# Prologue of the recommender kernel: first-tile gather, field shuffle and first DNN layer pipelined by batch and spread over more engines

A Trainium2 kernel in raw Bass, reviewed for correctness before it was run.

## The reference

~~~python
import numpy as np
import jax
import jax.numpy as jnp
def _softmax(x, axis=-1):
    return jax.nn.softmax(x, axis=axis)
def _gelu(x):
    return jax.nn.gelu(x, approximate=True)
def _silu(x):
    return jax.nn.silu(x)
def _sigmoid(x):
    return jax.nn.sigmoid(x)
def _layernorm(x, axis=-1, eps=1e-05):
    m = jnp.mean(x, axis=axis, keepdims=True)
    v = jnp.var(x, axis=axis, keepdims=True)
    return (x - m) / jnp.sqrt(v + eps)
def _scatter_add(tgt, idx, src, axis=0):
    return tgt.at[idx].add(src)
def _segment_sum(src, seg, n):
    return jax.ops.segment_sum(src, seg, n)
kernel_name = 'mk_rec_standalone_d1_rec_r8_1d18ba'
def setup_inputs(seed: int=0):
    np.random.seed(seed)
    _w = jnp.asarray
    def _rec_inputs():
        import jax
        import jax.numpy as jnp
        _rk = jax.random.key(seed)
        r_X = jax.random.randint(jax.random.fold_in(_rk, 1), (2048, 39), 0, 1000, jnp.int32)
        return r_X
    r_X = _rec_inputs()
    def _L0_rec_setup():
        import jax, jax.numpy as jnp
        import numpy as np
        NUM_FIELDS = 39
        VOCAB_PER_FIELD = 1000
        EMB = 64
        HEADS = 2
        LAYERS = 3
        BATCH = 2048
        FLAT = NUM_FIELDS * EMB
        def _mhsa(x, Wq, Wk, Wv, Wr):
            B, n, D = x.shape
            dh = D // HEADS
            q = (x @ Wq).reshape(B, n, HEADS, dh)
            k = (x @ Wk).reshape(B, n, HEADS, dh)
            v = (x @ Wv).reshape(B, n, HEADS, dh)
            scores = jnp.einsum('bihd,bjhd->bhij', q, k)
            attn = jax.nn.softmax(scores, axis=-1)
            out = jnp.einsum('bhij,bjhd->bihd', attn, v).reshape(B, n, D)
            out = out + x @ Wr
            return jax.nn.relu(out)
        key = jax.random.key(seed)
        ks = jax.random.split(key, 12)
        X = jax.random.randint(ks[0], (BATCH, NUM_FIELDS), 0, VOCAB_PER_FIELD, dtype=jnp.int64 if jax.config.jax_enable_x64 else jnp.int32)
        emb_table = jax.random.normal(ks[1], (NUM_FIELDS * VOCAB_PER_FIELD, EMB), jnp.float32) * 0.05
        WQ = jax.random.normal(ks[2], (LAYERS, EMB, EMB), jnp.float32) * 0.05
        WK = jax.random.normal(ks[3], (LAYERS, EMB, EMB), jnp.float32) * 0.05
        WV = jax.random.normal(ks[4], (LAYERS, EMB, EMB), jnp.float32) * 0.05
        WR = jax.random.normal(ks[5], (LAYERS, EMB, EMB), jnp.float32) * 0.05
        W1 = jax.random.normal(ks[6], (FLAT, 512), jnp.float32) * 0.02
        b1 = jnp.zeros((512,), jnp.float32)
        W2 = jax.random.normal(ks[7], (512, 256), jnp.float32) * 0.02
        b2 = jnp.zeros((256,), jnp.float32)
        W3 = jax.random.normal(ks[8], (256, 1), jnp.float32) * 0.02
        b3 = jnp.zeros((1,), jnp.float32)
        Wlin = jax.random.normal(ks[9], (FLAT, 1), jnp.float32) * 0.02
        return {'X': X, 'emb_table': emb_table, 'WQ': WQ, 'WK': WK, 'WV': WV, 'WR': WR, 'W1': W1, 'b1': b1, 'W2': W2, 'b2': b2, 'W3': W3, 'b3': b3, 'Wlin': Wlin}
    _L0_rec_all = _L0_rec_setup()
    _L0_rec_in = {k: v for k, v in _L0_rec_all.items() if k in ('emb_table', 'WQ', 'WK', 'WV', 'WR', 'W1', 'b1', 'W2', 'b2', 'W3', 'b3', 'Wlin')}
    del _L0_rec_all
    return {'r_X': r_X, 'L0_rec_emb_table': _L0_rec_in['emb_table'], 'L0_rec_WQ': _L0_rec_in['WQ'], 'L0_rec_WK': _L0_rec_in['WK'], 'L0_rec_WV': _L0_rec_in['WV'], 'L0_rec_WR': _L0_rec_in['WR'], 'L0_rec_W1': _L0_rec_in['W1'], 'L0_rec_b1': _L0_rec_in['b1'], 'L0_rec_W2': _L0_rec_in['W2'], 'L0_rec_b2': _L0_rec_in['b2'], 'L0_rec_W3': _L0_rec_in['W3'], 'L0_rec_b3': _L0_rec_in['b3'], 'L0_rec_Wlin': _L0_rec_in['Wlin']}
def reference(r_X, L0_rec_emb_table, L0_rec_WQ, L0_rec_WK, L0_rec_WV, L0_rec_WR, L0_rec_W1, L0_rec_b1, L0_rec_W2, L0_rec_b2, L0_rec_W3, L0_rec_b3, L0_rec_Wlin):
    import jax
    import jax.numpy as jnp
    def _L0_rec_ref(X, emb_table, WQ, WK, WV, WR, W1, b1, W2, b2, W3, b3, Wlin):
        import jax, jax.numpy as jnp
        import numpy as np
        NUM_FIELDS = 39
        VOCAB_PER_FIELD = 1000
        EMB = 64
        HEADS = 2
        LAYERS = 3
        BATCH = 2048
        FLAT = NUM_FIELDS * EMB
        def _mhsa(x, Wq, Wk, Wv, Wr):
            B, n, D = x.shape
            dh = D // HEADS
            q = (x @ Wq).reshape(B, n, HEADS, dh)
            k = (x @ Wk).reshape(B, n, HEADS, dh)
            v = (x @ Wv).reshape(B, n, HEADS, dh)
            scores = jnp.einsum('bihd,bjhd->bhij', q, k)
            attn = jax.nn.softmax(scores, axis=-1)
            out = jnp.einsum('bhij,bjhd->bihd', attn, v).reshape(B, n, D)
            out = out + x @ Wr
            return jax.nn.relu(out)
        offsets = jnp.arange(NUM_FIELDS, dtype=X.dtype) * VOCAB_PER_FIELD
        embed_x = emb_table[X + offsets[None, :]]
        att = embed_x
        for i in range(LAYERS):
            att = _mhsa(att, WQ[i], WK[i], WV[i], WR[i])
        B = att.shape[0]
        att_output = jax.nn.relu(att.reshape(B, FLAT) @ Wlin)
        h = embed_x.reshape(B, FLAT)
        h = jax.nn.relu(h @ W1 + b1)
        h = jax.nn.relu(h @ W2 + b2)
        dnn_output = jax.nn.relu(h @ W3 + b3)
        return jax.nn.sigmoid(att_output + dnn_output)
    y = _L0_rec_ref(r_X, L0_rec_emb_table, L0_rec_WQ, L0_rec_WK, L0_rec_WV, L0_rec_WR, L0_rec_W1, L0_rec_b1, L0_rec_W2, L0_rec_b2, L0_rec_W3, L0_rec_b3, L0_rec_Wlin)
    return y
_drawn_inputs = setup_inputs
def setup_inputs(seed=0):
    import zlib
    import numpy as np
    out = dict(_drawn_inputs(seed))
    spreads = {'L0_rec_b1': (0.0, 0.8), 'L0_rec_b2': (0.0, 0.8)}
    factors = {'L0_rec_emb_table': 8.0,
     'L0_rec_WQ': 8.0,
     'L0_rec_WK': 8.0,
     'L0_rec_WV': 8.0,
     'L0_rec_WR': 8.0,
     'L0_rec_W1': 8.0,
     'L0_rec_W2': 8.0,
     'L0_rec_W3': 8.0,
     'L0_rec_Wlin': 8.0}
    for name, (base, spread) in spreads.items():
        noise = np.random.default_rng([zlib.crc32(name.encode()), seed]).standard_normal(out[name].shape)
        drawn = base * np.exp(spread * noise) if base else spread * noise
        out[name] = jnp.asarray(drawn.astype(out[name].dtype))
    for name, factor in factors.items():
        out[name] = (out[name] * factor).astype(out[name].dtype)
    return out
~~~

## The kernel before

This version passed the check below.

~~~python
from contextlib import ExitStack
import concourse.bass as bass
from concourse import mybir
F32 = mybir.dt.float32
F32R = mybir.dt.float32r
BF16 = mybir.dt.bfloat16
I32 = mybir.dt.int32
ALU = mybir.AluOpType
ACTF = mybir.ActivationFunctionType
AX = mybir.AxisListType
def autoint(nc, X, table, WQ, WK, WV, WR, W1, b1, W2, b2, W3, b3, Wlin, out):
    BATCH, F = X.shape
    VOCAB = table.shape[0] // F
    D = table.shape[1]
    L = WQ.shape[0]
    H = 2
    DH = D // H
    N1, N2 = W1.shape[1], W2.shape[1]
    TB = 128
    TILES = BATCH // TB
    NP = TB // 2
    UP = 4
    C = UP * F
    UL = NP // UP
    NU = L * UL
    SL = 8
    VS = 4
    GROUPS = NU // SL
    MID = GROUPS // 2
    XC = NP * F
    FC = (F + 1) // 2
    LASTW = (F - 2 * (FC - 1)) * D
    BK = 4
    NB = FC // BK
    HF = H * F
    FOLDS = (F - 1).bit_length()
    MR = 64 + 2 * UP
    KR = 64 + F
    W = 512
    KC = N1 // 128
    ctx = ExitStack()
    with ctx:
        def sb(name, shape, dt=F32):
            return ctx.enter_context(nc.sbuf_tensor(name, shape, dt))
        def bank(name):
            return ctx.enter_context(nc.psum_tensor(name, [128, W], F32))
        def sem(name):
            return ctx.enter_context(nc.semaphore(name))
        ident = sb("ident", [128, 128])
        ones = sb("ones", [128, 2, DH])
        ones_c = sb("ones_c", [128, 1])
        sel_f = sb("sel_f", [MR, UP, KR])
        sel = sb("sel", [MR, UP * KR], BF16)
        w_in = sb("w_in", [D, 2 * L, D])
        wT = sb("wT", [D, 2 * L, D])
        w_all = sb("w_all", [128, L, 4 * 128])
        w_hi = sb("w_hi", [128, GROUPS, 3 * 128], F32R)
        w_lo = sb("w_lo", [128, GROUPS, 3 * 128], F32R)
        w_v = sb("w_v", [128, GROUPS, D])
        w_y = sb("w_y", [128, 2, 2 * 128], F32R)
        w_r = sb("w_r", [128, 2, 128], F32R)
        w1 = sb("w1", [128, FC, N1])
        w2 = sb("w2", [128, KC, N2])
        b1_b = sb("b1_b", [128, N1])
        b2_b = sb("b2_b", [128, N2])
        w3_b = sb("w3_b", [128, N2])
        b3_b = sb("b3_b", [128, 1])
        wl_in = sb("wl_in", [F, 2, D])
        wl = sb("wl", [128, F])
        idx_in = sb("idx_in", [128, TILES, F], I32)
        f_off = sb("f_off", [128, F], I32)
        idx = sb("idx", [128, TILES * F], I32)
        idx_t = sb("idx_t", [128, F], I32)
        emb = sb("emb", [128, F * D])
        embT = sb("embT", [128, FC, TB])
        xs = sb("xs", [128, (L + 1) * XC])
        x_hi = sb("x_hi", [128, SL // 2, 2 * C], F32R)
        x_lo = sb("x_lo", [128, SL // 2, 2 * C], F32R)
        x_bd = sb("x_bd", [128, 2, UP, KR])
        yv = sb("yv", [128, VS, UP, HF + D])
        v_sb = sb("v_sb", [128, VS, UP, D])
        s_sb = sb("s_sb", [KR, 2, UP, HF])
        p_sb = sb("p_sb", [KR, 2, UP, H, F])
        mx = sb("mx", [HF, 2 * UP])
        m_parts = sb("m_parts", [MR, HF], BF16)
        m_rest = sb("m_rest", [2 * UP, HF])
        rden = sb("rden", [128, C])
        att = sb("att", [128, C])
        pre = sb("pre", [128, VS, C])
        prod = sb("prod", [128, NP, F])
        red = sb("red", [128, TILES * NP])
        h1 = sb("h1", [128, N1])
        h1T = sb("h1T", [128, KC, 128])
        h2 = sb("h2", [128, N2])
        h2w = sb("h2w", [128, N2])
        dnn = sb("dnn", [128, TILES])
        att_o = sb("att_o", [128, TILES])
        dnn_o = sb("dnn_o", [128, TILES])
        tot = sb("tot", [128, TILES])
        y_out = sb("y_out", [TILES, 128])
        Yb, Tb, Ob, Hb = (bank(n) for n in ("Yb", "Tb", "Ob", "Hb"))
        SV = [ctx.enter_context(nc.psum_tensor(n, [128, 2 * W], F32)) for n in ("SV0", "SV1")]
        PW = HF + D
        def sv_view(slot, rows, lo, hi):
            return SV[slot][rows, :].rearrange("q (b w) -> q b w", w=W)[:, :, 0:2 * PW].rearrange(
                "q b (p c) -> q b p c", c=PW)[:, :, :, lo:hi]
        def sv_at(slot, p, rows, lo, hi):
            at = (p // 2) * W + (p % 2) * PW
            return SV[slot][rows, at + lo:at + hi]
        ld_w = sem("ld_w")
        ld_i = sem("ld_i")
        ld_d = sem("ld_d")
        pre_pool = sem("pre_pool")
        pre_dve = sem("pre_dve")
        pre_pe = sem("pre_pe")
        weights_ready = sem("weights_ready")
        idx_ready = sem("idx_ready")
        gathered = sem("gathered")
        tr_ps = sem("tr_ps")
        embT_ready = sem("embT_ready")
        l1_ps = sem("l1_ps")
        h1_ready = sem("h1_ready")
        h1T_ps = sem("h1T_ps")
        h1T_ready = sem("h1T_ready")
        l2_ps = sem("l2_ps")
        shuffled = sem("shuffled")
        h2_ready = sem("h2_ready")
        h2w_ready = sem("h2w_ready")
        lin_free = sem("lin_free")
        idx_copied = sem("idx_copied")
        red_done = sem("red_done")
        red_last = sem("red_last")
        dchain = sem("dchain")
        pe_passed = sem("pe_passed")
        act_passed = sem("act_passed")
        pool_passed = sem("pool_passed")
        x_copied = sem("x_copied")
        xh_ready = sem("xh_ready")
        xl_ready = sem("xl_ready")
        w_ready = sem("w_ready")
        y_ps = sem("y_ps")
        y_ready = sem("y_ready")
        s_ps = sem("s_ps")
        s_ready = sem("s_ready")
        t_ps = sem("t_ps")
        m_ready = sem("m_ready")
        mt_ps = sem("mt_ps")
        split = sem("split")
        m_split = sem("m_split")
        e_ps = sem("e_ps")
        den_ps = sem("den_ps")
        p_ready = sem("p_ready")
        o_ps = sem("o_ps")
        rden_ready = sem("rden_ready")
        att_ready = sem("att_ready")
        pre_ready = sem("pre_ready")
        x_new = sem("x_new")
        fin_pe = sem("fin_pe")
        fin_dve = sem("fin_dve")
        fin_act = sem("fin_act")
        stored = sem("stored")
        LD_W = 16 * (2 + 2 * L + 2 * L + 2)
        LD_D = 16 * 7
        block = ctx.enter_context(nc.Block())
        def walk(eng, step, middle=None):
            def rest(tile, inner):
                if middle is None:
                    with eng.Fori(1, GROUPS - 1) as g:
                        for s in range(SL):
                            step(tile * GROUPS + g, g, s, 1, None, tile)
                else:
                    with eng.Fori(1, MID) as g:
                        for s in range(SL):
                            step(tile * GROUPS + g, g, s, 1, None, tile)
                    middle(tile)
                    with eng.Fori(MID, GROUPS - 1) as g:
                        for s in range(SL):
                            step(tile * GROUPS + g, g, s, 1, None, tile)
                for s in range(SL):
                    step(tile * GROUPS + (GROUPS - 1), GROUPS - 1, s, 1, s if inner else None, tile)
            for s in range(SL):
                step(0, 0, s, 0, None, 0)
            with eng.Fori(0, TILES - 1) as tile:
                rest(tile, True)
                for s in range(SL):
                    step((tile + 1) * GROUPS, 0, s, 1, None, tile + 1)
            rest(TILES - 1, False)
            for s in range(SL):
                step(TILES * GROUPS, 0, s, 2, None, None)
        def unit_at(g, s, k):
            return NU + s - k if type(g) is int and g == 0 and s < k else g * SL + (s - k)
        def w_count(group, k):
            return group * 2 + k
        def next_two(group, g, s, extra):
            two, done = s // 2 + 1, group * (SL // 2) + (s // 2 + 2)
            if s < SL - 2:
                return (g * SL + (s + 2)) * C, two, done
            if type(g) is int and g == GROUPS - 1:
                return None if extra is None else (0, 0, done)
            return (g * SL + SL) * C, 0, done
        def has(part, s, k):
            return (part == 0 and s - k >= 0) or part == 1 or (part == 2 and s - k < 0)
        def count(group, s, k):
            return group * SL + (s - k + 1)
        @block.sync
        def _(sp):
            sp.dma_start(idx_in[:], X.rearrange("(t p) f -> p t f", p=TB)).then_inc(ld_i, 16)
            sp.dma_start(w_in[:, 0:L, :], WQ.rearrange("l d c -> d l c")).then_inc(ld_w, 16)
            sp.dma_start(w_in[:, L:2 * L, :], WK.rearrange("l d c -> d l c")).then_inc(ld_w, 16)
            sp.wait_ge(pre_pool, 1)
            for l in range(L):
                for e in range(2):
                    lo = 64 * e
                    sp.dma_start(w_all[lo:lo + D, l, 256 + lo:256 + lo + D], WR[l]).then_inc(ld_w, 16)
                    sp.dma_start(w_all[lo:lo + D, l, 384:384 + D], WV[l]).then_inc(ld_w, 16)
            for e in range(2):
                sp.dma_start(wl_in[:, e, :], Wlin.rearrange("(f d) o -> f (d o)", f=F)).then_inc(ld_w, 16)
            sp.dma_start(w1[:, 0:FC - 1, :],
                         W1[0:(FC - 1) * 128, :].rearrange("(c p) n -> p c n", p=128)).then_inc(ld_d, 16)
            sp.dma_start(w1[0:LASTW, FC - 1, :], W1[(FC - 1) * 128:, :]).then_inc(ld_d, 16)
            sp.dma_start(w2[:], W2.rearrange("(c p) n -> p c n", p=128)).then_inc(ld_d, 16)
            sp.dma_start(b1_b[:], b1[None, :].to_broadcast([128, N1])).then_inc(ld_d, 16)
            sp.dma_start(b2_b[:], b2[None, :].to_broadcast([128, N2])).then_inc(ld_d, 16)
            sp.dma_start(w3_b[:], W3.rearrange("n o -> o n").to_broadcast([128, N2])).then_inc(ld_d, 16)
            sp.dma_start(b3_b[:], b3[None, :].to_broadcast([128, 1])).then_inc(ld_d, 16)
            sp.wait_ge(fin_act, 1)
            sp.dma_start(out.rearrange("(t p) o -> t (p o)", p=128), y_out[:]).then_inc(stored, 16)
            sp.wait_ge(stored, 16)
        @block.gpsimd
        def _(pool):
            nc.gpsimd.memset(w_all[:], 0.0).then_inc(pre_pool, 1)
            nc.gpsimd.iota(f_off[:], pattern=[[VOCAB, F]], base=0, channel_multiplier=0).then_inc(pre_pool, 1)
            nc.gpsimd.memset(ident[:], 0.0).then_inc(pre_pool, 1)
            nc.gpsimd.memset(sel_f[:], 0.0).then_inc(pre_pool, 1)
            pool.wait_ge(pre_pool, 4)
            nc.gpsimd.affine_select(out=ident[:], in_=ident[:], compare_op=ALU.not_equal, fill=1.0, base=0,
                                    pattern=[[-1, 128]], channel_multiplier=1).then_inc(pre_pool, 1)
            for part, row0 in enumerate((0, 32, 64)):
                for e in range(2):
                    cols = sel_f[:, :, 64 * e:64 * e + F]
                    done = nc.gpsimd.affine_select(out=cols, in_=cols, compare_op=ALU.not_equal, fill=-1.0, base=-row0 - e,
                                                   pattern=[[-2, UP], [0, F]], channel_multiplier=1)
                done.then_inc(pre_pool, 1)
                if part < 2:
                    pool.wait_ge(pre_pool, 6 + part)
            def gather():
                for f in range(F):
                    nc.gpsimd.indirect_dma_start(
                        out=emb[:, f * D:(f + 1) * D], out_offset=None, in_=table,
                        in_offset=bass.IndirectOffsetOnAxis(ap=idx_t[:, f:f + 1], axis=0),
                    ).then_inc(gathered, 16)
            pool.wait_ge(idx_ready, 1)
            nc.gpsimd.tensor_copy(idx_t[:], idx[:, 0:F]).then_inc(idx_copied, 1)
            pool.wait_ge(idx_copied, 1)
            gather()
            def lin(tile):
                pool.wait_ge(x_new, tile * NU + NU)
                nc.gpsimd.tensor_tensor(prod[:], xs[:, L * XC:(L + 1) * XC].rearrange("p (n f) -> p n f", f=F),
                                        wl[:, None, :].to_broadcast([128, NP, F]), ALU.mult).then_inc(lin_free, 1)
                pool.wait_ge(lin_free, tile + 2)
                pool.sem_inc(pool_passed, 1)
                n, done = F, 0
                while n > 1:
                    half = (n + 1) // 2
                    dst = red[:, bass.ds(tile * NP, NP)] if n == 2 else prod[:, :, 0:n - half]
                    a, b = prod[:, :, 0:n - half], prod[:, :, half:n]
                    if n == 2:
                        a, b = a.rearrange("p n o -> p (n o)"), b.rearrange("p n o -> p (n o)")
                    nc.gpsimd.tensor_tensor(dst, a, b, ALU.add).then_inc(red_done, 1)
                    n, done = half, done + 1
                    pool.wait_ge(red_done, tile * FOLDS + done)
                    pool.sem_inc(pool_passed, 1)
            def shuffle(tile):
                for k in range(NB):
                    pool.wait_ge(embT_ready, tile * NB + (k + 1))
                    pool.sem_inc(pool_passed, 1)
                    for e in range(2):
                        for odd in range(2):
                            n = BK - 1 if odd and k == NB - 1 else BK
                            src = embT[64 * odd:64 * odd + D, k * BK:k * BK + n, NP * e:NP * (e + 1)]
                            dst = xs[64 * e:64 * e + D, 0:XC].rearrange("q (p f) -> q f p", f=F)
                            f0 = 2 * BK * k + odd
                            nc.gpsimd.tensor_copy(dst[:, f0:f0 + 2 * (n - 1) + 1:2, :], src).then_inc(shuffled, 1)
                            pool.wait_ge(shuffled, tile * (NB * 4) + (k * 4 + e * 2 + odd + 1))
                            pool.sem_inc(pool_passed, 1)
            def gather_for(tile):
                pool.wait_ge(tr_ps, tile * NB)
                pool.sem_inc(pool_passed, 1)
                nc.gpsimd.tensor_copy(idx_t[:], idx[:, bass.ds(tile * F, F)]).then_inc(idx_copied, 1)
                pool.wait_ge(idx_copied, tile + 1)
                pool.sem_inc(pool_passed, 1)
                gather()
            shuffle(0)
            gather_for(1)
            with pool.Fori(0, TILES - 2) as tile:
                shuffle(tile + 1)
                gather_for(tile + 2)
                lin(tile)
            shuffle(TILES - 1)
            lin(TILES - 2)
        @block.tensor
        def _(pe):
            pe.wait_ge(pre_pool, 5)
            pe.wait_ge(ld_w, LD_W)
            for k in range(2 * L):
                nc.tensor.transpose(Yb[0:D, k * D:(k + 1) * D], w_in[:, k, :], ident[0:D, 0:D])
            nc.tensor.transpose(Tb[0:128, 0:F], wl_in[:].rearrange("f e d -> f (e d)"),
                                ident[0:F, 0:F]).then_inc(pre_pe, 1)
            pe.wait_ge(pre_dve, 1)
            for l in range(L):
                for h in range(H):
                    for e in range(2):
                        last = nc.tensor.matmul([SV[1], SV[0]][h][64 * e:64 * e + D, l * D:(l + 1) * D],
                                                wT[DH * h:DH * (h + 1), l, :],
                                                wT[DH * h:DH * (h + 1), L + l, :], start=True, stop=True)
            last.then_inc(pre_pe, 1)
            def extra_work(k, t):
                if k < NB:
                    if k == 0:
                        pe.wait_ge(gathered, (t + 1) * (16 * F))
                    for c in range(BK):
                        n = k * BK + c
                        w = LASTW if n == FC - 1 else 128
                        last = nc.tensor.transpose(Tb[0:w, c * 128:(c + 1) * 128], emb[:, n * 128:n * 128 + w], ident[:])
                    last.then_inc(tr_ps, 1)
                elif k == NB:
                    for n in range(FC):
                        w = LASTW if n == FC - 1 else 128
                        last = nc.tensor.matmul(Tb[:], embT[0:w, n, :], w1[0:w, n, :], start=(n == 0), stop=(n == FC - 1))
                    last.then_inc(l1_ps, 1)
                elif k == NB + 1:
                    for c in range(KC):
                        last = nc.tensor.transpose(Tb[:, c * 128:(c + 1) * 128], h1[:, c * 128:(c + 1) * 128], ident[:])
                    last.then_inc(h1T_ps, 1)
                elif k == NB + 2:
                    for c in range(KC):
                        last = nc.tensor.matmul(Tb[:, 0:N2], h1T[:, c, :], w2[:, c, :], start=(c == 0), stop=(c == KC - 1))
                    last.then_inc(l2_ps, 1)
            def extra_read(k, t):
                if k < NB:
                    pe.wait_ge(embT_ready, t * NB + (k + 1))
                elif k == NB:
                    pe.wait_ge(h1_ready, t + 1)
                elif k == NB + 1:
                    pe.wait_ge(h1T_ready, t + 1)
                else:
                    pe.wait_ge(h2_ready, t + 1)
                pe.sem_inc(pe_passed, 1)
            def product(out_ps, w, at, slot):
                nc.tensor.matmul(out_ps, w[:, 0, at:at + 128], x_lo[:, slot, :], start=True, stop=False)
                nc.tensor.matmul(out_ps, w[:, 1, at:at + 128], x_hi[:, slot, :], start=False, stop=False)
                return nc.tensor.matmul(out_ps, w[:, 0, at:at + 128], x_hi[:, slot, :], start=False, stop=True)
            def step(group, g, s, part, extra, tile):
                def cnt(k):
                    return count(group, s, k)
                if has(part, s, 4):
                    pe.wait_ge(p_ready, cnt(4))
                    pe.sem_inc(pe_passed, 1)
                elif has(part, s, 1):
                    pe.wait_ge(y_ready, cnt(1))
                    pe.sem_inc(pe_passed, 1)
                if has(part, s, 4):
                    if part == 1 or has(part, s, 5):
                        pe.wait_ge(rden_ready, cnt(5))
                    for e in range(2):
                        for h in range(H):
                            po = 64 * e + DH * h
                            last = nc.tensor.matmul(Hb[po:po + DH, 0:C], ones[0:KR, e, :], p_sb[:, (s - 4) % 2, :, h, :],
                                                    start=True, stop=True)
                    last.then_inc(den_ps, 1)
                if has(part, s, 3):
                    pe.wait_ge(m_ready, cnt(3))
                    nc.tensor.transpose(Hb[0:2 * UP, C:C + HF], mx[:], ident[0:HF, 0:HF]).then_inc(mt_ps, 1)
                if has(part, s, 2):
                    pe.wait_ge(x_copied, cnt(2))
                    for p in range(UP):
                        last = nc.tensor.matmul(sv_at(s % 2, p, slice(0, KR), 0, PW),
                                                x_bd[:, s % 2, p, :], yv[:, (s - 2) % VS, p, :],
                                                start=(p % 2 == 0), stop=(p % 2 == 1), skip_group_check=True)
                    last.then_inc(s_ps, 1)
                if extra is not None:
                    extra_work(extra, tile + 1)
                if has(part, s, 0):
                    if s == 0:
                        pe.wait_ge(w_ready, w_count(group, 1))
                        pe.sem_inc(pe_passed, 1)
                    if s % 2 == 0:
                        pe.wait_ge(xl_ready, group * (SL // 2) + (s // 2 + 1))
                    product(Yb[:, 0:2 * C], w_y, (s % 2) * 128, s // 2).then_inc(y_ps, 1)
                if has(part, s, 4):
                    if (part == 1 or has(part, s, 5)) and (s % 2 == 0 or not has(part, s, 3)):
                        pe.wait_ge(pre_ready, cnt(5))
                        if s % 2 == 1 or s == 4:
                            pe.sem_inc(pe_passed, 1)
                    if s % 2 == 0:
                        if s == 4:
                            pe.wait_ge(w_ready, w_count(group, 2))
                        product(Ob[:, C:3 * C], w_r, 0, ((s - 4) % SL) // 2)
                if has(part, s, 3):
                    pe.wait_ge(m_split, cnt(3))
                    for p in range(UP):
                        last = nc.tensor.matmul(sv_at((s - 3) % 2, p, slice(0, KR), 0, HF), sel[:, p * KR:(p + 1) * KR],
                                                m_parts[:], start=False, stop=True, skip_group_check=True)
                    last.then_inc(e_ps, 1)
                if extra is not None:
                    extra_read(extra, tile + 1)
                if has(part, s, 2):
                    pe.wait_ge(s_ready, cnt(2))
                    for p in range(UP):
                        last = nc.tensor.transpose(Tb[0:HF, p * 128:p * 128 + KR], s_sb[:, s % 2, p, :],
                                                   ident[0:KR, 0:KR])
                    last.then_inc(t_ps, 1)
                if has(part, s, 4):
                    for p in range(UP):
                        for e in range(2):
                            for h in range(H):
                                lo, po = 64 * e, 64 * e + DH * h
                                last = nc.tensor.matmul(Ob[po:po + DH, p * F:(p + 1) * F],
                                                        v_sb[lo:lo + F, (s - 4) % VS, p, DH * h:DH * (h + 1)],
                                                        p_sb[lo:lo + F, (s - 4) % 2, p, h, :],
                                                        start=True, stop=True)
                    last.then_inc(o_ps, 1)
            pe.wait_ge(weights_ready, 1)
            pe.wait_ge(ld_d, LD_D)
            for k in range(NB + 3):
                extra_work(k, 0)
                extra_read(k, 0)
            walk(pe, step)
            pe.wait_ge(red_done, (TILES - 1) * FOLDS)
            pe.wait_ge(red_last, 1)
            for t in range(TILES):
                for e in range(2):
                    lo = 64 * e
                    last = nc.tensor.matmul(Yb[lo:lo + NP, t:t + 1], red[lo:lo + D, t * NP:(t + 1) * NP],
                                            ones_c[lo:lo + D, :], start=True, stop=True)
            last.then_inc(fin_pe, 1)
            pe.wait_ge(fin_dve, 2)
            nc.tensor.transpose(Tb[0:TILES, 0:128], tot[:], ident[:]).then_inc(fin_pe, 1)
        @block.scalar
        def _(act):
            def extra_evac(k, t):
                if k < NB:
                    act.wait_ge(tr_ps, t * NB + (k + 1))
                    n = BK - 1 if k == NB - 1 else BK
                    last = nc.scalar.copy(embT[:, k * BK:k * BK + n, :].rearrange("q c b -> q (c b)"), Tb[:, 0:n * 128])
                    if n < BK:
                        last = nc.scalar.copy(embT[0:LASTW, k * BK + n, :], Tb[0:LASTW, n * 128:])
                    last.then_inc(embT_ready, 1)
                elif k == NB + 1:
                    act.wait_ge(h1T_ps, t + 1)
                    nc.scalar.activation(h1T[:].rearrange("q k b -> q (k b)"), Tb[:], ACTF.Relu).then_inc(h1T_ready, 1)
            def step(group, g, s, part, extra, tile):
                def cnt(k):
                    return count(group, s, k)
                if part < 2:
                    if s == 0:
                        for i, w in enumerate((w_hi, w_lo)):
                            done = nc.scalar.copy(w_y[:, i, :], w[:, bass.ds(g, 1), 0:256].rearrange("q g c -> q (g c)"))
                        done.then_inc(w_ready, 1)
                    if s == 3:
                        for i, w in enumerate((w_hi, w_lo)):
                            done = nc.scalar.copy(w_r[:, i, :], w[:, bass.ds(g, 1), 256:384].rearrange("q g c -> q (g c)"))
                        done.then_inc(w_ready, 1)
                    if s in (1, 3):
                        for slot in (s - 1, s):
                            nc.scalar.copy(yv[:, slot, :, HF:HF + D],
                                           w_v[:, bass.ds(g, 1), :].to_broadcast([128, UP, D]))
                if has(part, s, 1):
                    for e in range(2):
                        lo = 64 * e
                        done = nc.scalar.copy(x_bd[lo:lo + D, (s - 1) % 2, :, lo:lo + F],
                                              xs[lo:lo + D, bass.ds(unit_at(g, s, 1) * C, C)].rearrange("q (p f) -> q p f", p=UP))
                    done.then_inc(x_copied, 1)
                if part < 2 and s % 2 == 0:
                    two = next_two(group, g, s, extra)
                    if two is not None:
                        if s == SL - 2 and type(g) is int and g == GROUPS - 1:
                            act.wait_ge(shuffled, (tile + 2) * (NB * 4))
                            act.sem_inc(act_passed, 1)
                        nc.scalar.copy(x_hi[:, two[1], :], xs[:, bass.ds(two[0], 2 * C)]).then_inc(xh_ready, 1)
                if has(part, s, 2):
                    act.wait_ge(s_ps, cnt(2))
                    nc.scalar.copy(s_sb[:, s % 2, :, :].rearrange("q (b p) c -> q b p c", p=2),
                                   sv_view(s % 2, slice(0, KR), 0, HF)).then_inc(s_ready, 1)
                    nc.scalar.copy(v_sb[0:KR, (s - 2) % VS, :, :].rearrange("q (b p) c -> q b p c", p=2),
                                   sv_view(s % 2, slice(0, KR), HF, PW))
                if extra is not None:
                    extra_evac(extra, tile + 1)
                if has(part, s, 0):
                    act.wait_ge(y_ps, cnt(0))
                    h, u = s % 2, (s - s % 2) % VS
                    nc.scalar.copy(yv[:, u:u + 2, :, h * F:(h + 1) * F].rearrange("q u p f -> q (u p) f"),
                                   Yb[:, 0:2 * C].rearrange("q (n f) -> q n f", f=F)).then_inc(y_ready, 1)
                if has(part, s, 3):
                    act.wait_ge(e_ps, cnt(3))
                    nc.scalar.activation(p_sb[:, (s - 3) % 2, :, :, :].rearrange("q (b p) h f -> q b p (h f)", p=2),
                                         sv_view((s - 3) % 2, slice(0, KR), 0, HF), ACTF.Exp).then_inc(p_ready, 1)
                if has(part, s, 5):
                    act.wait_ge(pre_ready, cnt(5))
                    at = (unit_at(g, s, 5) + UL) * C
                    nc.scalar.activation(xs[:, bass.ds(at, C)], pre[:, s % VS, :], ACTF.Relu).then_inc(x_new, 1)
            def before_last_layer(tile):
                act.wait_ge(lin_free, tile + 1)
                act.sem_inc(act_passed, 1)
            act.wait_ge(weights_ready, 1)
            for k in range(NB + 3):
                extra_evac(k, 0)
            act.wait_ge(shuffled, NB * 4)
            nc.scalar.copy(x_hi[:, 0, :], xs[:, 0:2 * C]).then_inc(xh_ready, 1)
            walk(act, step, before_last_layer)
            act.wait_ge(fin_pe, 2)
            nc.scalar.activation(y_out[:], Tb[0:TILES, 0:128], ACTF.Sigmoid).then_inc(fin_act, 1)
        @block.vector
        def _(dve):
            nc.vector.memset(x_bd[:], 0.0)
            nc.vector.memset(m_parts[:], 0.0)
            nc.vector.memset(ones[:], 0.0).then_inc(dchain, 1)
            dve.wait_ge(dchain, 1)
            dve.wait_ge(ld_i, 16)
            dve.wait_ge(pre_pool, 8)
            nc.vector.tensor_tensor(idx[:].rearrange("q (t f) -> q t f", f=F), idx_in[:],
                                    f_off[:, None, :].to_broadcast([128, TILES, F]), ALU.add).then_inc(idx_ready, 1)
            nc.vector.memset(ones_c[:], 1.0)
            for e in range(2):
                nc.vector.memset(ones[64 * e:64 * e + 32, e, :], 1.0)
                nc.vector.memset(ones[64 * e + 32:64 * e + F, e, :], 1.0)
            nc.vector.tensor_copy(sel[:], sel_f[:].rearrange("q p j -> q (p j)")).then_inc(lin_free, 1)
            dve.wait_ge(pre_pe, 1)
            nc.vector.tensor_copy(wl[:], Tb[:, 0:F])
            nc.vector.tensor_copy(wT[:].rearrange("q k d -> q (k d)"), Yb[0:D, 0:2 * L * D]).then_inc(pre_dve, 1)
            dve.wait_ge(pre_pe, 2)
            for e in range(2):
                lo = 64 * e
                for h in range(H):
                    last = nc.vector.tensor_copy(
                        w_all[lo:lo + D, :, h * 128 + lo:h * 128 + lo + D],
                        [SV[1], SV[0]][h][lo:lo + D, 0:L * D].rearrange("q (l d) -> q l d", l=L))
            last.then_inc(dchain, 1)
            dve.wait_ge(dchain, 2)
            n = GROUPS // L
            for l in range(L):
                done = nc.vector.tensor_copy(w_v[:, l * n:(l + 1) * n, :],
                                             w_all[:, l:l + 1, 384:384 + D].to_broadcast([128, n, D]))
                done = nc.vector.tensor_copy(w_hi[:, l * n:(l + 1) * n, :],
                                             w_all[:, l:l + 1, 0:384].to_broadcast([128, n, 384]))
            done.then_inc(dchain, 1)
            dve.wait_ge(dchain, 3)
            for l in range(L):
                done = nc.vector.tensor_tensor(w_lo[:, l * n:(l + 1) * n, :],
                                               w_all[:, l:l + 1, 0:384].to_broadcast([128, n, 384]),
                                               w_hi[:, l * n:(l + 1) * n, :], ALU.subtract)
            done.then_inc(weights_ready, 1)
            dve.wait_ge(weights_ready, 1)
            dve.wait_ge(ld_d, LD_D)
            def extra_dnn(k, t):
                if k == NB:
                    dve.wait_ge(l1_ps, t + 1)
                    nc.vector.tensor_tensor(h1[:], Tb[:], b1_b[:], ALU.add).then_inc(h1_ready, 1)
                elif k == NB + 2:
                    dve.wait_ge(l2_ps, t + 1)
                    nc.vector.tensor_tensor(h2[:], Tb[:, 0:N2], b2_b[:], ALU.add).then_inc(h2_ready, 1)
                    dve.wait_ge(h2_ready, t + 1)
                    nc.vector.scalar_tensor_tensor(out=h2w[:], in0=h2[:], scalar=0.0, in1=w3_b[:],
                                                   op0=ALU.max, op1=ALU.mult).then_inc(h2w_ready, 1)
                    dve.wait_ge(h2w_ready, t + 1)
                    nc.vector.tensor_reduce(dnn[:, bass.ds(t, 1)], h2w[:], AX.X, ALU.add)
            def step(group, g, s, part, extra, tile):
                def cnt(k):
                    return count(group, s, k)
                m = Hb[0:2 * UP, C:C + HF]
                parts = [m_parts[32 * i:32 * i + 2 * UP, :] for i in range(3)]
                if has(part, s, 5):
                    dve.wait_ge(o_ps, cnt(5))
                    dve.wait_ge(rden_ready, cnt(5))
                    nc.vector.tensor_tensor(att[:], Ob[:, 0:C], rden[:], ALU.mult).then_inc(att_ready, 1)
                if has(part, s, 3):
                    dve.wait_ge(mt_ps, cnt(3))
                    nc.vector.tensor_copy(parts[0], m).then_inc(split, 1)
                if has(part, s, 5):
                    half = C + ((s - 5) % 2) * C
                    dve.wait_ge(att_ready, cnt(5))
                    nc.vector.tensor_tensor(pre[:, s % VS, :], Ob[:, half:half + C], att[:], ALU.add).then_inc(pre_ready, 1)
                if has(part, s, 3):
                    dve.wait_ge(split, cnt(3) * 3 - 2)
                    nc.vector.tensor_tensor(m_rest[:], m, parts[0], ALU.subtract).then_inc(split, 1)
                if has(part, s, 3):
                    dve.wait_ge(split, cnt(3) * 3 - 1)
                    nc.vector.tensor_copy(parts[1], m_rest[:]).then_inc(split, 1)
                    dve.wait_ge(split, cnt(3) * 3)
                    nc.vector.tensor_tensor(parts[2], m_rest[:], parts[1], ALU.subtract).then_inc(m_split, 1)
                if has(part, s, 4):
                    dve.wait_ge(den_ps, cnt(4))
                    nc.vector.reciprocal(rden[:], Hb[:, 0:C]).then_inc(rden_ready, 1)
                if extra is not None:
                    extra_dnn(extra, tile + 1)
                if has(part, s, 2):
                    dve.wait_ge(t_ps, cnt(2))
                    nc.vector.tensor_reduce(mx[:], Tb[0:HF, :].rearrange("q (n j) -> q n j", j=64)[:, :, 0:F],
                                            AX.X, ALU.max).then_inc(m_ready, 1)
                if part < 2 and s % 2 == 0:
                    two = next_two(group, g, s, extra)
                    if two is not None:
                        split_low(*two)
            def split_low(at, slot, done):
                dve.wait_ge(xh_ready, done)
                nc.vector.tensor_tensor(x_lo[:, slot, :], xs[:, bass.ds(at, 2 * C)], x_hi[:, slot, :],
                                        ALU.subtract).then_inc(xl_ready, 1)
            for k in range(NB + 3):
                extra_dnn(k, 0)
            split_low(0, 0, 1)
            walk(dve, step)
            dve.wait_ge(x_new, TILES * NU)
            dve.wait_ge(red_done, (TILES - 1) * FOLDS)
            nc.vector.tensor_tensor(prod[:], xs[:, L * XC:(L + 1) * XC].rearrange("p (n f) -> p n f", f=F),
                                    wl[:, None, :].to_broadcast([128, NP, F]), ALU.mult).then_inc(dchain, 1)
            dve.wait_ge(dchain, 4)
            nc.vector.tensor_reduce(red[:, (TILES - 1) * NP:], prod[:], AX.X, ALU.add).then_inc(red_last, 1)
            dve.wait_ge(fin_pe, 1)
            nc.vector.tensor_scalar(att_o[:], Yb[:, 0:TILES], 0.0, None, ALU.max)
            nc.vector.tensor_scalar(dnn_o[:], dnn[:], b3_b[:, 0:1], 0.0, ALU.add, ALU.max).then_inc(fin_dve, 1)
            dve.wait_ge(fin_dve, 1)
            nc.vector.tensor_tensor(tot[:], att_o[:], dnn_o[:], ALU.add).then_inc(fin_dve, 1)
_INS = ["r_X", "L0_rec_emb_table", "L0_rec_WQ", "L0_rec_WK", "L0_rec_WV", "L0_rec_WR", "L0_rec_W1", "L0_rec_b1",
        "L0_rec_W2", "L0_rec_b2", "L0_rec_W3", "L0_rec_b3", "L0_rec_Wlin"]
def kernel(**inputs):
    import numpy as np
    import concourse.bacc as bacc
    from concourse.bass_utils import run_bass_kernel_spmd
    nc = bacc.Bacc("TRN2", target_bir_lowering=False, num_devices=1)
    arrays, args = {}, []
    for name in _INS:
        a = np.ascontiguousarray(inputs[name])
        arrays[name] = a
        args.append(nc.dram_tensor(name, a.shape, mybir.dt.from_np(a.dtype), kind="ExternalInput").ap())
    out = nc.dram_tensor("y", (inputs["r_X"].shape[0], 1), F32, kind="ExternalOutput").ap()
    autoint(nc, *args, out)
    r = run_bass_kernel_spmd(nc, [arrays], core_ids=[0])
    return r.results[0]["y"]
~~~

## The change

The work before the main loop on the first batch tile is shortened. The first gather signals five semaphores, one per batch of eight fields, so TensorE can transpose a batch as soon as its rows land. Each transposed batch goes straight into a first-layer accumulation held in `Hb`, which is idle at that point. VectorE does the first tile's shuffle into `xs`, which frees GpSimd to start the gather for tile 1 at once.

~~~diff
--- before.py
+++ after.py
@@ -115,8 +115,9 @@
         pre_pe = sem("pre_pe")
         weights_ready = sem("weights_ready")
         idx_ready = sem("idx_ready")
         gathered = sem("gathered")
+        first_gathered = [sem(f"first_gathered{k}") for k in range(NB)]
         tr_ps = sem("tr_ps")
         embT_ready = sem("embT_ready")
         l1_ps = sem("l1_ps")
         h1_ready = sem("h1_ready")
@@ -225,8 +226,17 @@
             sp.dma_start(b3_b[:], b3[None, :].to_broadcast([128, 1])).then_inc(ld_d, 16)
             sp.wait_ge(fin_act, 1)
             sp.dma_start(out.rearrange("(t p) o -> t (p o)", p=128), y_out[:]).then_inc(stored, 16)
             sp.wait_ge(stored, 16)
+        def shuffle_batch(eng, k, after):
+            for e in range(2):
+                for odd in range(2):
+                    n = BK - 1 if odd and k == NB - 1 else BK
+                    src = embT[64 * odd:64 * odd + D, k * BK:k * BK + n, NP * e:NP * (e + 1)]
+                    dst = xs[64 * e:64 * e + D, 0:XC].rearrange("q (p f) -> q f p", f=F)
+                    f0 = 2 * BK * k + odd
+                    eng.tensor_copy(dst[:, f0:f0 + 2 * (n - 1) + 1:2, :], src).then_inc(shuffled, 1)
+                    after(k, e, odd)
         @block.gpsimd
         def _(pool):
             nc.gpsimd.memset(w_all[:], 0.0).then_inc(pre_pool, 1)
             nc.gpsimd.iota(f_off[:], pattern=[[VOCAB, F]], base=0, channel_multiplier=0).then_inc(pre_pool, 1)
@@ -242,18 +252,19 @@
                                                    pattern=[[-2, UP], [0, F]], channel_multiplier=1)
                 done.then_inc(pre_pool, 1)
                 if part < 2:
                     pool.wait_ge(pre_pool, 6 + part)
-            def gather():
+            def gather(first=False):
                 for f in range(F):
+                    done = first_gathered[f // (2 * BK)] if first else gathered
                     nc.gpsimd.indirect_dma_start(
                         out=emb[:, f * D:(f + 1) * D], out_offset=None, in_=table,
                         in_offset=bass.IndirectOffsetOnAxis(ap=idx_t[:, f:f + 1], axis=0),
-                    ).then_inc(gathered, 16)
+                    ).then_inc(done, 16)
             pool.wait_ge(idx_ready, 1)
             nc.gpsimd.tensor_copy(idx_t[:], idx[:, 0:F]).then_inc(idx_copied, 1)
             pool.wait_ge(idx_copied, 1)
-            gather()
+            gather(first=True)
             def lin(tile):
                 pool.wait_ge(x_new, tile * NU + NU)
                 nc.gpsimd.tensor_tensor(prod[:], xs[:, L * XC:(L + 1) * XC].rearrange("p (n f) -> p n f", f=F),
                                         wl[:, None, :].to_broadcast([128, NP, F]), ALU.mult).then_inc(lin_free, 1)
@@ -273,25 +284,19 @@
             def shuffle(tile):
                 for k in range(NB):
                     pool.wait_ge(embT_ready, tile * NB + (k + 1))
                     pool.sem_inc(pool_passed, 1)
-                    for e in range(2):
-                        for odd in range(2):
-                            n = BK - 1 if odd and k == NB - 1 else BK
-                            src = embT[64 * odd:64 * odd + D, k * BK:k * BK + n, NP * e:NP * (e + 1)]
-                            dst = xs[64 * e:64 * e + D, 0:XC].rearrange("q (p f) -> q f p", f=F)
-                            f0 = 2 * BK * k + odd
-                            nc.gpsimd.tensor_copy(dst[:, f0:f0 + 2 * (n - 1) + 1:2, :], src).then_inc(shuffled, 1)
-                            pool.wait_ge(shuffled, tile * (NB * 4) + (k * 4 + e * 2 + odd + 1))
-                            pool.sem_inc(pool_passed, 1)
+                    def one_at_a_time(k, e, odd):
+                        pool.wait_ge(shuffled, tile * (NB * 4) + (k * 4 + e * 2 + odd + 1))
+                        pool.sem_inc(pool_passed, 1)
+                    shuffle_batch(nc.gpsimd, k, one_at_a_time)
             def gather_for(tile):
                 pool.wait_ge(tr_ps, tile * NB)
                 pool.sem_inc(pool_passed, 1)
                 nc.gpsimd.tensor_copy(idx_t[:], idx[:, bass.ds(tile * F, F)]).then_inc(idx_copied, 1)
                 pool.wait_ge(idx_copied, tile + 1)
                 pool.sem_inc(pool_passed, 1)
                 gather()
-            shuffle(0)
             gather_for(1)
             with pool.Fori(0, TILES - 2) as tile:
                 shuffle(tile + 1)
                 gather_for(tile + 2)
@@ -313,22 +318,26 @@
                         last = nc.tensor.matmul([SV[1], SV[0]][h][64 * e:64 * e + D, l * D:(l + 1) * D],
                                                 wT[DH * h:DH * (h + 1), l, :],
                                                 wT[DH * h:DH * (h + 1), L + l, :], start=True, stop=True)
             last.then_inc(pre_pe, 1)
+            def first_layer(out_ps, begin, end):
+                for n in range(begin, end):
+                    w = LASTW if n == FC - 1 else 128
+                    last = nc.tensor.matmul(out_ps[:], embT[0:w, n, :], w1[0:w, n, :], start=(n == 0), stop=(n == FC - 1))
+                return last
             def extra_work(k, t):
                 if k < NB:
-                    if k == 0:
-                        pe.wait_ge(gathered, (t + 1) * (16 * F))
+                    if type(t) is int and t == 0:
+                        pe.wait_ge(first_gathered[k], 16 * min(2 * BK, F - 2 * BK * k))
+                    elif k == 0:
+                        pe.wait_ge(gathered, t * (16 * F))
                     for c in range(BK):
                         n = k * BK + c
                         w = LASTW if n == FC - 1 else 128
                         last = nc.tensor.transpose(Tb[0:w, c * 128:(c + 1) * 128], emb[:, n * 128:n * 128 + w], ident[:])
                     last.then_inc(tr_ps, 1)
                 elif k == NB:
-                    for n in range(FC):
-                        w = LASTW if n == FC - 1 else 128
-                        last = nc.tensor.matmul(Tb[:], embT[0:w, n, :], w1[0:w, n, :], start=(n == 0), stop=(n == FC - 1))
-                    last.then_inc(l1_ps, 1)
+                    first_layer(Tb, 0, FC).then_inc(l1_ps, 1)
                 elif k == NB + 1:
                     for c in range(KC):
                         last = nc.tensor.transpose(Tb[:, c * 128:(c + 1) * 128], h1[:, c * 128:(c + 1) * 128], ident[:])
                     last.then_inc(h1T_ps, 1)
@@ -422,10 +431,15 @@
                     last.then_inc(o_ps, 1)
             pe.wait_ge(weights_ready, 1)
             pe.wait_ge(ld_d, LD_D)
             for k in range(NB + 3):
-                extra_work(k, 0)
+                if k == NB:
+                    last.then_inc(l1_ps, 1)
+                else:
+                    extra_work(k, 0)
                 extra_read(k, 0)
+                if k < NB:
+                    last = first_layer(Hb, k * BK, (k + 1) * BK)
             walk(pe, step)
             pe.wait_ge(red_done, (TILES - 1) * FOLDS)
             pe.wait_ge(red_last, 1)
             for t in range(TILES):
@@ -551,12 +565,12 @@
                                                w_hi[:, l * n:(l + 1) * n, :], ALU.subtract)
             done.then_inc(weights_ready, 1)
             dve.wait_ge(weights_ready, 1)
             dve.wait_ge(ld_d, LD_D)
-            def extra_dnn(k, t):
+            def extra_dnn(k, t, first_ps=Tb):
                 if k == NB:
                     dve.wait_ge(l1_ps, t + 1)
-                    nc.vector.tensor_tensor(h1[:], Tb[:], b1_b[:], ALU.add).then_inc(h1_ready, 1)
+                    nc.vector.tensor_tensor(h1[:], first_ps[:], b1_b[:], ALU.add).then_inc(h1_ready, 1)
                 elif k == NB + 2:
                     dve.wait_ge(l2_ps, t + 1)
                     nc.vector.tensor_tensor(h2[:], Tb[:, 0:N2], b2_b[:], ALU.add).then_inc(h2_ready, 1)
                     dve.wait_ge(h2_ready, t + 1)
@@ -604,10 +618,13 @@
             def split_low(at, slot, done):
                 dve.wait_ge(xh_ready, done)
                 nc.vector.tensor_tensor(x_lo[:, slot, :], xs[:, bass.ds(at, 2 * C)], x_hi[:, slot, :],
                                         ALU.subtract).then_inc(xl_ready, 1)
-            for k in range(NB + 3):
-                extra_dnn(k, 0)
+            for k in range(NB):
+                dve.wait_ge(embT_ready, k + 1)
+                shuffle_batch(nc.vector, k, lambda k, e, odd: None)
+            for k in range(NB, NB + 3):
+                extra_dnn(k, 0, first_ps=Hb)
             split_low(0, 0, 1)
             walk(dve, step)
             dve.wait_ge(x_new, TILES * NU)
             dve.wait_ge(red_done, (TILES - 1) * FOLDS)
~~~

## The check

The check is the build for the chip, then a run in the instruction-level simulator with its race detector on. The run must end, and the outputs must be finite and agree with the reference within bounds. The ways it can end:

A. it passes
B. a data race: two accesses to the same memory (SBUF, PSUM or DRAM) that nothing orders, a PSUM bank conflict among them
C. a semaphore race: a wait that different increments can meet, or an increment or clear that is not ordered with a wait and can change what the wait sees
D. deadlock or hang: instructions wait on each other for ever, whether the build finds the cycle, the simulator stops, or the run times out
E. NaN or inf turns up in an output or on the way
F. wrong values: finite, but they differ from the reference by more than the check allows
G. a read of memory that was never written or still holds another tile's data, or an access out of bounds
H. the build refuses the kernel: no space, an operand or instruction that the hardware rules do not allow, or a check of the builder such as low-precision accumulation
I. the chip stops the program with an error

## The review, before the run

Constants: F=39, FC=20, BK=4, NB=5, TILES=16, FOLDS=6, `2 * BK`=8.

**First gather.** `first_gathered[f // (2 * BK)]` puts 8, 8, 8, 8 and 7 DMAs on the five semaphores. The waits `16 * min(2 * BK, F - 2 * BK * k)` are 128 four times and then 112, so each wait needs every increment of its semaphore. Chunks 4k..4k+3 of `emb` hold fields 8k..8k+7, so the batches match. Chunk 19 is 64 wide, which is field 38 alone.

**`gathered` afterwards.** It now counts from tile 1. `gather_for(t)` adds 624 and TensorE waits `t * (16 * F)`, so t=1 gives 624 and t=15 gives 9360. In the loop `t` is an expression, so `type(t) is int and t == 0` holds only in the prologue.

**`idx_t` and `emb` reuse.** `gather_for(1)` waits `tr_ps` ≥ 5. The fifth increment follows the waits on all five `first_gathered` semaphores and all transposes of `emb`. Both the index overwrite and the new rows are therefore ordered.

**`Hb`.** The accumulation opens at n=0 over all 512 columns and closes at n=19. NB·BK = 20 covers every chunk once.
- The transposes in between go to `Tb`, another bank, so their starts cannot clear `Hb`'s written bits. The Trainium skill's PSUM page limits that clearing to the bank written.
- - `last.then_inc(l1_ps, 1)` lands on the n=19 matmul, because `last` is the instruction that `first_layer(Hb, k * BK, (k + 1) * BK)` returned for k = 4.
- VectorE reads `first_ps=Hb` after `l1_ps`, and TensorE waits `h1_ready` in `extra_read(NB, 0)`. The main loop's first writes to `Hb` (steps 3 and 4) come after that.
- Loop calls of `extra_dnn` keep the default `Tb`.

**`Tb`.** Transposes of batch k+1 follow the wait on `embT_ready` k+1, after ScalarE has read batch k. The h1 transposes follow `embT_ready` 5 and `h1_ready`.

**`embT`.** TensorE and VectorE both read batch k after `embT_ready` ≥ k+1. ScalarE overwrites it for tile 1 only after its own `act.wait_ge(shuffled, NB * 4)` and after `tr_ps` 6, which TensorE raises later in its program than the first-layer reads. In batch 4 the odd copy takes three chunks, so the unwritten upper half of chunk 19 is not read.

**`shuffled`, now with two incrementing engines.** VectorE gives 5·4 = 20. GpSimd's first increment for tile 1 follows `embT_ready` 6, which ScalarE raises after its wait for 20. No later increment can stand in for an early one. GpSimd's first wait is 21 and ScalarE's next is 40. `lin_free` already has the same VectorE-then-GpSimd form.

**`xs`.** ScalarE reads after 20. `split_low(0, 0, 1)` reads VectorE's own writes, but waits `xh_ready` from ScalarE's later copy, so a semaphore covers that same-engine read. GpSimd's tile 1 writes follow through `embT_ready` 6.

**Least trust: the VectorE copies with no waits between them.** GpSimd waits after each copy; VectorE passes `lambda k, e, odd: None`.
- The two `e` halves use different partitions.
- For one `e`, even and odd copies write addresses f + 39p with different f below 39, so no element is shared, only the address span.
- The passing version already has unwaited writes with overlapping spans: VectorE into `w_all` for h=0 and 1, and GpSimd's `affine_select` pair on `sel_f`.
- Those interleave contiguous runs rather than single elements, so a coarse overlap test remains a small risk.

**Operand rules.** The copies have two free dimensions and shift partitions 64→0 and 0→64. The split into `m_parts` already shifts partitions on VectorE.

**Deadlock.** TensorE needs DMA and ScalarE, then VectorE's `h1_ready` and `h2_ready`. ScalarE needs TensorE, then VectorE's shuffle. VectorE needs ScalarE, then `l1_ps`. GpSimd needs only `tr_ps` 5 before its second gather. There is no cycle.

**Numerics.** The matmul order and fp32 operands are unchanged; only the bank differs. Five more semaphores bring the total to under sixty.

Chances: A 88%, B 5%, C 2%, D 1%, E 0.5%, F 1%, G 1%, H 1%, I 0.5%.

Forecast: A

## The result

The version passed the check.

## Which parts matter

Each of these was run through the same check:

- the change without its part at lines 255 to 285 (from `gather()`) of the kernel before: deadlocked ("DeadlockException: Deadlock detected! / simulate(): machine quiescent with 37 timeline(s) still parked — deadlock: /   core 0 I-231: parked on SemWait { wait: SyncWait { sync_type: semaphore, id: 114, ant_name: Some("tr_ps"), wait_mode: sem_ge_imm, wait_value: Some(5), wait_reg: None }, receive_overhead_ns: 8 }")
- the change without its part at lines 327 to 428 (from `for n in range(FC):`) of the kernel before: read memory that it had not written, or went out of bounds ("RuntimeError: Attempt to read data for psum tensor Hb (id: 4) accessed memory that's uninitialized")

## Why

**The first gather and its semaphores.** `done = first_gathered[f // (2 * BK)] if first else gathered` gives five semaphores 8, 8, 8, 8 and 7 DMAs. TensorE waits `16 * min(2 * BK, F - 2 * BK * k)`, which is 128 four times and then 112. Each wait needs every increment of its own semaphore, so no other batch's DMA can meet it early. With one shared semaphore, a wait for 128 could be met by increments of later DMAs; the Trainium skill's DMA page says that an intermediate count does not tell which bytes have landed (not run).

The first run with a part left out shows that the producer side is needed. It restores the plain `gather()` call and GpSimd's old shuffle body, so nothing increments `first_gathered`.
- In code order, TensorE's prologue puts `pe.wait_ge(first_gathered[k], ...)` ahead of the transposes that increment `tr_ps`.
- GpSimd runs its first gather and then, in `gather_for(1)`, waits for `tr_ps` at 5.
- TensorE never gets past its wait on `first_gathered[0]`, so GpSimd parks on `tr_ps` with `wait_value: Some(5)`. ScalarE's own wait for 5 comes after a wait for 1, so the printed wait is read here as GpSimd's.

**`gathered` shifted by one tile.** Tile 1's gather brings it to 39·16 = 624, and TensorE now waits `t * (16 * F)`. With the old `(t + 1) * (16 * F)`, TensorE would wait for 1248 before tile 1's transposes. GpSimd issues tile 2's gather only after `shuffle(tile + 1)` has seen `embT_ready` reach 6, which needs those transposes. That would be a deadlock (not run).

**`Hb` as the first layer's accumulator.** `first_layer(Hb, k * BK, (k + 1) * BK)` covers chunks 0 to 19 once each, starts at n=0 and stops at n=19. The transposes between its pieces write `Tb`. The Trainium skill's PSUM page confines the clearing of written bits to the bank written, so the open sum survives. Interleaving both in one bank could have lost partial sums (not run).

VectorE reads `first_ps[:]` after `l1_ps`, which is incremented by the n=19 matmul. The second run with a part left out shows that the two ends must agree. TensorE there accumulates in `Tb` again and still increments `l1_ps`, while VectorE reads `Hb`. The simulator refuses the read of "psum tensor Hb". The semaphore was satisfied, but the bank was the wrong one.

**`shuffled` with two incrementing engines.** VectorE contributes 5·4 = 20. GpSimd's first increment needs `embT_ready` at 6, which ScalarE raises only after `act.wait_ge(shuffled, NB * 4)`. So 20 can come from VectorE alone. Keeping `shuffle(0)` on GpSimd as well would have mixed the two sources (not run).

**`emb`, `idx_t` and `embT` used again.** `gather_for(1)` waits for `tr_ps` at 5, after all first-tile transposes of `emb` and all five gather waits. ScalarE overwrites `embT` for tile 1 after the wait for 20 and after a sixth `tr_ps`. TensorE issues that sixth increment after its first-layer reads.

**VectorE copies with no wait between them.** For one `e`, the even and odd copies write elements f + 39p with different f below 39, so they share an address span but no element. The full version passed with the race detector on.

**What is not settled.** Neither run isolates VectorE's shuffle loop, the `gathered` shift or the absent waits. How much time the change saves is not shown.

## On a chip

The pass does not show the speed gained: the Trainium skill's SBUF page says that a VectorE copy in a 2-port mode locks GpSimd out of writing DMA descriptors, so the new fp32 shuffle copies may hold back the gather for tile 1. The unchanged code also has `nc.vector.tensor_tensor(parts[2], m_rest[:], parts[1], ALU.subtract)`, whose two SBUF inputs start at partitions 0 and 32. The Trainium skill's VectorE page lists that form as one that can hang with a later VectorE instruction and that the compiler back end refuses, and no run on a chip is shown.

## The review in hindsight

The forecast was right. The deciding steps were the counts: 8, 8, 8, 8 and 7 DMAs against waits of 128 and 112, `gathered` at 624 for tile 1, and VectorE's 20 increments of `shuffled` before GpSimd can add any. The account of `Hb` was also right that `l1_ps` rides on the n=19 matmul and that the transposes stay in `Tb`.

The two runs with parts left out agree with the links it traced: `tr_ps` at 5 hangs on `first_gathered`, and `first_ps=Hb` needs the matmuls into `Hb`.

At the place it trusted least, the VectorE copies with no waits, it showed that f + 39p never collides and left a coarse overlap test as a small risk; the race detector raised nothing there.

## What to carry to other kernels

When the first trip of a pipeline gets its own semaphore or its own bank, change producer and consumer together: here a consumer waiting on semaphores that nothing incremented deadlocked, and a reader of a bank that nothing had written was refused although its semaphore wait was met. Recount every later wait on a semaphore that lost its first contribution. Where DMAs of several batches are in flight together and finish independently, give each batch that is awaited separately its own semaphore, and wait for its full count. Before leaving an accumulation open across other TensorE work, check which PSUM banks that work writes: a matmul or transpose that starts a group in the same bank can clear the open sum's written bits.
